# A change to a kernel

A Trainium2 kernel in raw Bass for eight cores. Each change is traced through the code before it is run; then its result is given, and at the end why.

## The inputs

From the reference program:

~~~python
kernel_name = 'mk_vit_tower_cls_d2_tok_img256_r4_586269'
~~~

The reference program's inputs, by name, type and shape, before any split over the cores:

~~~text
x: float32 [128, 64, 64, 3]
cls_tok: float32 [1, 1, 64]
L0_tok_fc0_w: float32 [3, 32]
L0_tok_fc0_b: float32 [32]
L0_tok_ln0_g: float32 [32]
L0_tok_ln0_b: float32 [32]
L0_tok_w1r: float32 [4, 32, 32, 12, 12]
L0_tok_w1i: float32 [4, 32, 32, 12, 12]
L0_tok_w2r: float32 [4, 32, 32, 12, 12]
L0_tok_w2i: float32 [4, 32, 32, 12, 12]
L0_tok_conv_w: float32 [4, 32, 32]
L0_tok_conv_b: float32 [4, 32]
L0_tok_ln_g: float32 [4, 32]
L0_tok_ln_b: float32 [4, 32]
L0_tok_fc1_w: float32 [32, 128]
L0_tok_fc1_b: float32 [128]
L0_tok_fc2_w: float32 [128, 64]
L0_tok_fc2_b: float32 [64]
L0_tok_fc3_w: float32 [64, 1]
L0_tok_fc3_b: float32 [1]
L0_attn_w_qkv: float32 [192, 64]
L0_attn_w_proj: float32 [64, 64]
L0_attn_b_proj: float32 [64]
L0_attn_rel_bias: float32 [127]
L0_ffn_gamma: float32 [64]
L0_ffn_beta: float32 [64]
L0_ffn_Wr: float32 [64, 8]
L0_ffn_br: float32 [8]
L0_ffn_W1: float32 [8, 64, 128]
L0_ffn_b1: float32 [8, 128]
L0_ffn_W2: float32 [8, 128, 64]
L0_ffn_b2: float32 [8, 64]
L1_attn_t: float32 [4]
L1_attn_w_qkv: float32 [64, 384]
L1_attn_mem_kv: float32 [2, 4, 32, 4]
L1_attn_w_out: float32 [128, 64]
L1_attn_b_out: float32 [64]
L1_attn_g_out: float32 [64]
L1_attn_g_pre: float32 [64]
L1_ffn_W1: float32 [64, 256]
L1_ffn_b1: float32 [256]
L1_ffn_Wg: float32 [256, 8]
L1_ffn_bg: float32 [8]
L1_ffn_Wd: float32 [8, 256, 64]
L1_ffn_bd: float32 [8, 64]
~~~

## The kernel

This version passes the check below. Parts that the changes do not touch are left out, as marked.

~~~python
from contextlib import ExitStack
import numpy as np
import concourse.bass as bass
from concourse import mybir
ALU = mybir.AluOpType
ACT = mybir.ActivationFunctionType
AX = mybir.AxisListType
F32 = mybir.dt.float32
BF16 = mybir.dt.bfloat16
F16 = mybir.dt.float16
SIDE = 64
CH = 32
LAYERS = 4
# ... lines 14 to 18 left out
CHUNK = 512
QCOLS = WJ * QI * SIDE
NCH = QCOLS // CHUNK
HALF_NCH = NCH // 2
VAR_ROWS = HALF_NCH * WQ
COPIES = 4
EPS = 1e-5
SK = 2 * KX
XROWS = NCH * 3 * WQ
# ... lines 28 to 32 left out
W_SCALE = 64.0
MIX_SCALE = 1.0 / 8
INV_SCALE = W_SCALE / MIX_SCALE
# ... lines 36 to 75 left out
def token_tower(nc, io, nq, bank, sem, sb, dram, tok):
    SLOTS = (LAYERS + 1) * nq
    FORWARD = LAYERS * nq
    HALF = MODES // 2
    spec_dram = dram("spec_dram", [nq, RK, 4 * VCOLS], F32)
    rstd_dram = dram("rstd_dram", [2, VAR_ROWS, COPIES, CHUNK], F32)
# ... lines 82 to 93 left out
    col_sum = sb("col_sum", [128, NCH * WQ], F32)
    bias_in = sb("bias_in", [128, LAYERS + 1], F32)
    bias = sb("bias", [128, LAYERS + 1], F32)
    gain = sb("gain", [128, LAYERS + 1], F32)
    shift = sb("shift", [128, LAYERS + 1], F32)
    STACK = 3 * CH
    fc1_w = sb("fc1_w", [STACK, 128], F16)
    fc1_b = sb("fc1_b", [128, 1], F32)
    fc2_w = sb("fc2_w", [128, 2 * 64], F16)
    fc2_b = sb("fc2_b", [128, 1], F32)
    fc3_sel = sb("fc3_sel", [128, 2 * 16 * 32], F16)
    fc3_b = sb("fc3_b", [64, 1], F32)
    mix_w = [sb(f"mix_w{n}", [128, MODES * CH], F32) for n in range(2)]
    w_fold = sb("w_fold", [128, MODES * CH // 8], F32)
    hidden = [sb(f"hidden{n}", [128, 2 * QCOLS], F16) for n in range(nq)]
    x_in = hidden[nq - 1][0:XROWS, 0:2 * CHUNK].bitcast(F32)
    x16 = [hidden[nq - 1][0:XROWS, (2 + 2 * n) * CHUNK:(4 + 2 * n) * CHUNK] for n in range(2)]
    DEVS = 11
    dev = sb("dev", [128, DEVS * CHUNK], F32)
    rows = sb("rows", [128, QCOLS], F32)
    SQ = 2
    squares = sb("squares", [128, SQ * CHUNK], F32)
    spec_y = sb("spec_y", [128, 2 * CH * 2 * SK], F16)
    half_inv = [sb(f"half_inv{n}", [SK * QI, 2 * CH * SIDE], F16) for n in range(2)]
    mixed_in = sb("mixed_in", [96, VCOLS], F32)
    mixed = sb("mixed", [96, 2 * VCOLS], F16)
    spec = sb("spec", [128, MODES * QI], F32)
    variants = sb("variants", [128, MODES * NV * QI], F32)
    stage = sb("stage", [128, MODES * QI], F32)
    VARS = 64
# ... lines 124 to 130 stand in the diff
    rows16, spare16 = rows[:].bitcast(F16), last_w[:].bitcast(F16)
    H1, H1_PAIRS, H2 = 4, 8, 4
    hidden1_full = [rows[:, b * CHUNK:(b + 1) * CHUNK] for b in range(H1)]
    halves = [rows16[:, b * CHUNK:(b + 1) * CHUNK] for b in range(2 * H1, QCOLS * 2 // CHUNK)]
    halves += [spec_y[:, b * CHUNK:(b + 1) * CHUNK] for b in range(2 * CH * 2 * SK // CHUNK)]
    after_stacks = 2 * WQ * 2 * CHUNK
    halves += [spare_w[:].bitcast(F16)[:, after_stacks + b * CHUNK:after_stacks + (b + 1) * CHUNK] for b in range(2)]
    hidden1 = [halves[2 * b:2 * b + 2] for b in range(H1_PAIRS)]
    hidden2_full = [last_w[:, b * CHUNK:(b + 1) * CHUNK] for b in range(H2)]
    hidden2 = [[spare16[:, (2 * H2 + 2 * b + e) * CHUNK:(2 * H2 + 2 * b + e + 1) * CHUNK] for e in range(2)]
               for b in range(H2)]
    logits = last_w[:, 4 * H2 * CHUNK // 2:(4 * H2 + 2) * CHUNK // 2]
    tok_rows = last_w[:, (4 * H2 + 2) * CHUNK // 2:(4 * H2 + 2) * CHUNK // 2 + 2 * SIDE]
    STACKS, UNIT = 3, 2 * CHUNK
    EARLY_UNITS = 2
    UNITS = QCOLS // UNIT
    stacked = [place[:].bitcast(F16)[0:STACK, n * WQ * UNIT:(n + 1) * WQ * UNIT]
               for place, n in ((spare_w, 0), (spare_w, 1), (variants, 0))]
    fc0_w = half_inv[1][0:XROWS, 0:2 * NCH * 128]
    raw = {}
    for place, group in ((dev, (("fc0_w", XROWS, NCH * 128),)),
                         (spec_y[:].bitcast(F32), (("conv_w", 128, LAYERS * 128), ("fc1_w", STACK, 128),
                                                   ("fc2_w", 128, 64), ("fc3_sel", 128, 16 * 32)))):
        at = 0
        for name, p, cols in group:
# ... lines 156 to 165 left out
    names = ("first_in norm_in late_in early_step fc0_ready late_step weights0_in weights1_in fold_w centered vary_done vary_act vary_dve spec_stored "
             "mixed_loaded mixed_high mixed_split tok_stored x_loaded x_high x_split "
             "inv_half_ps inv_half_high inv_half conv_done dev_ready square_ready var_added "
             "var_read rstd_step rstd_ready rstd_stored cls_stored normed gelu_done "
# ... lines 170 to 174 left out
    scale_in = [sem(f"scale_in{n}") for n in range(SCALES)]
# ... lines 176 to 186 left out
             + [(fc1_b[:], "fc1_b"), (fc2_b[:], "fc2_b"), (fc3_b[:], "fc3_b")]}
    n_loads = {group: 16 * len(v) for group, v in loads.items()}
    def half_view(g, part, f):
        return half_inv[g % 2][:].rearrange("p (h x e j) -> p h e x j", h=2, x=WQ * 4, e=8)[:, part, 2 * f:2 * f + 2]
    def rows_view(part, f):
        return rows16.rearrange("p (h a w c) -> p h w a c", h=2, a=2, w=WJ)[:, part, 4 * f:4 * f + 4]
    def spec_y_view(part, f):
        return spec_y[:].rearrange("p (h e c k) -> p h c e k", h=2, k=KX, c=CH)[:, part, 8 * f:8 * f + 8]
    def mix_out(f):
        return inv_ps[f % 2][:, f // 2 * KX * NV * QI:(f // 2 + 1) * KX * NV * QI]
    def has_inverse(g):
        return nq <= g < SLOTS
    def has_forward(g):
        return 0 <= g < FORWARD
    def has_last_modes(g):
        return g == FORWARD - 1
    def conv_bank(g, t):
        return conv_ps[t % 2 if g <= FORWARD + 1 else 0]
    def dev_chunk(g, t):
        n = (NCH * g + t) % DEVS
        return dev[:, n * CHUNK:(n + 1) * CHUNK]
    TURN_AT = {4: 0, 5: 1, 6: 2}
    FORWARD_W_AT = 3
    VARY_AT = {4: 0, 5: 1}
    INVERSE_AT = 6
# ... lines 212 to 219 stand in the diff
    WEIGHT_PIECES = 4
    STACK_AT = {2: (0, 3), 4: (1, 0), 5: (1, 1), 7: (1, 2)}
    PAIRS = NCH * WQ // 2
    CONV_STEPS, LATE_STEPS = 5, 11
    FC2_LAG, FC3_LAG = 3, 5
    HEAD_SLOTS = PAIRS + FC3_LAG
    def pairs_at(t):
        return range(HEAD_SLOTS * t // NCH, HEAD_SLOTS * (t + 1) // NCH)
    FC2_BEFORE = pairs_at(INVERSE_AT)[0] - FC2_LAG
    FOLDS = 6
    MIX_FILLS = KY // 4
    MIX_ORDER = (0, 2, 1)
    def sp_program(sp):
        def load_x(g):
            if g >= 1:
                sp.wait_ge(s["x_split"], g)
            sp.dma_start(x_in, io["x"][g]).then_inc(s["x_loaded"], 16)
        def load_weights(layer, piece):
            n = MODES * CH // WEIGHT_PIECES
            sp.dma_start(mix_w[layer % 2][:, piece * n:(piece + 1) * n], io["mix_w"][layer][:, piece * n:(piece + 1) * n]
                         ).then_inc(s[f"weights{layer % 2}_in"], 16)
        def store_rstd(g, half):
            sp.wait_ge(s["rstd_ready"], 2 * g + half + 1)
            if g > 0:
                sp.wait_ge(s["normed"], NCH * (g - 1) + HALF_NCH * (half + 1))
            for k in range(COPIES):
                sp.dma_start(rstd_dram[half][:, k].rearrange("r (u e) -> u r e", e=VARS), rstd[half][:]
                             ).then_inc(s["rstd_stored"], 16)
        def load_scale(n):
            g, t = divmod(n, NCH)
            half, c = divmod(t, HALF_NCH)
            sp.wait_ge(s["rstd_stored"], 16 * COPIES * (2 * g + half + 1))
            if n >= SCALES:
                sp.wait_ge(s["normed"], n + 1 - SCALES)
            sp.dma_start(scale[n % SCALES][:], rstd_dram[half, c * WQ:(c + 1) * WQ].rearrange(
                "q k x -> (q k) x").unsqueeze(1).to_broadcast([WQ * COPIES, CH // COPIES, CHUNK])).then_inc(scale_in[n % SCALES], 16)
# ... lines 256 to 271 left out
        def stack(i, k):
            n = UNITS * i + k
            sp.wait_ge(s["h_ready"], NCH * FORWARD + 2 * (n + 1))
            if n == 0:
                sp.wait_ge(s["mix_done"], MIX_FILLS * (FORWARD - nq))
            if n == EARLY_UNITS:
                sp.wait_ge(s["mix_done"], MIX_FILLS * FORWARD)
# ... lines 279 to 294 left out
        for g in range(-1, SLOTS):
            if g + 3 < nq:
                load_x(g + 3)
            if g == FORWARD + 1:
                stack(0, EARLY_UNITS)
            for t in range(NCH):
# ... lines 301 to 304 left out
                if 0 <= NCH * g + t + AHEAD < NCH * SLOTS:
                    load_scale(NCH * g + t + AHEAD)
# ... lines 307 to 314 left out
                if t == TOKENS_AT and g > FORWARD + 1:
                    store_tokens(g - FORWARD - 2)
                if g >= FORWARD and t in STACK_AT:
                    ahead, k = STACK_AT[t]
                    i = g - FORWARD - 1 + ahead
# ... lines 320 to 324 left out
    def pe_program(pe):
        def inverse_w(g, f):
            gd = g - nq
            if f == 0:
# ... lines 329 to 332 left out
                else:
                    pe.wait_ge(s["mix_act"], MIX_FILLS * FORWARD)
                    pe.wait_ge(s["fc2_act"], FC2_BEFORE)
            if f >= 2:
                pe.wait_ge(s["inv_half"], D_FILLS * gd + f - 1)
            mv = mixed[:].rearrange("p (e o m) -> p e o m", e=2, o=8)
            for j in range(2):
                mm = product(inv_ps[f % 2][0:SK * QI, j * 256:(j + 1) * 256],
                             lambda e: mv[:, e, 2 * f + j, :],
                             lambda e: inv_w[:, e * 256:(e + 1) * 256])
            mm.then_inc(s["inv_half_ps"], 1)
        def add_var(g, t):
            pe.wait_ge(s["square_ready"], 8 * g + t + 1)
            if (g, t) == (0, 0):
                pe.wait_ge(s["norm_in"], n_loads["norm_in"])
            half, n = divmod(t, HALF_NCH)
            if n == 0 and g > 0:
                pe.wait_ge(s["var_read"], 2 * g + half - 1)
            for x in range(2):
                row = x * VAR_ROWS + n * WQ
                for j in range(4):
                    c = (t % SQ) * CHUNK + j * 2 * VARS + x * VARS
                    mm = nc.tensor.matmul(var_ps[half][CH * j:CH * (j + 1), :],
                                          mean_sel[:, CH - WQ - row:2 * CH - WQ - row], squares[:, c:c + VARS],
                                          start=(n == 0 and x == 0), stop=(n == HALF_NCH - 1 and x == 1))
            mm.then_inc(s["var_added"], 1)
        def convolve(g, t):
            P, i = divmod(g, nq)
# ... lines 361 to 367 stand in the diff
                        lambda e: x16[g % 2][:, e * CHUNK:(e + 1) * CHUNK]).then_inc(s["conv_done"], 1)
            else:
                if (g, t) == (nq, 0):
                    pe.wait_ge(s["late_step"], CONV_STEPS)
                pe.wait_ge(s["h_ready"], 8 * (g - nq) + t + 1)
                product(conv_bank(g, t)[:],
                        lambda e: conv_w[:, (e * LAYERS + P - 1) * 128:(e * LAYERS + P) * 128],
                        lambda e: hidden[i][:, e * QCOLS + t * CHUNK:e * QCOLS + (t + 1) * CHUNK],
                        stop=False)
        def conv_modes(g, t):
            if g < nq:
                return
            if t == 0:
                pe.wait_ge(s["inv_half"], D_FILLS * (g - nq + 1))
            hv = half_inv[g % 2][:].rearrange("p (e m j) -> p e j m", e=2, j=WJ)
            for j in range(2):
                wj = 2 * t + j
                mm = product(conv_bank(g, t)[:, j * 256:(j + 1) * 256],
                             lambda e: hv[:, e, wj],
                             lambda e: inv_y[:, e * 256:(e + 1) * 256],
                             start=False, stop=(j == 1))
            mm.then_inc(s["conv_done"], 1)
        def turn(g, f):
            if (g, f) == (0, 0):
                pe.wait_ge(s["late_in"], n_loads["late_in"])
# ... lines 393 to 450 left out
        def head(i, pairs):
            def fc1(v):
                t, half = divmod(v, 2)
                n = UNITS * i + t // 2
                if half == 0 and t % 2 == 0:
                    pe.wait_ge(stacked_in[n % STACKS], stack_loads * (n // STACKS + 1))
                if v == 0 and i == 0:
                    pe.wait_ge(s["late_step"], LATE_STEPS)
                    pe.wait_ge(s["fy_taken"], A_FILLS * FORWARD)
                for e in range(2):
                    q = 2 * half + e
                    if PAIRS * i + v >= 1:
                        pe.wait_ge(s["fc1_act"], 2 * (PAIRS * i + v) - 1 + e)
                    c = q * UNIT + t % 2 * CHUNK
                    nc.tensor.matmul(turn_ps[e][:], fc1_w[:], stacked[n % STACKS][:, c:c + CHUNK],
                                     start=True, stop=True).then_inc(s["fc1_done"], 1)
            def fc2(v):
                pe.wait_ge(s["low1"], 2 * (PAIRS * i + v + 1))
                if PAIRS * i + v >= 2:
                    pe.wait_ge(s["fc2_act"], PAIRS * i + v - 1)
                if i == 0 and v == FC2_BEFORE:
                    pe.wait_ge(s["inv_half"], D_FILLS * (SLOTS - nq))
                for n, (a, b) in enumerate(PASSES):
                    for e in range(2):
                        mm = nc.tensor.matmul(inv_ps[v % 2][64 * e:64 * e + 64, :], fc2_w[:, a * 64:(a + 1) * 64],
                                              hidden1[(2 * v + e) % H1_PAIRS][b][:], start=(n == 0), stop=(n == 2))
                mm.then_inc(s["fc2_done"], 1)
            def fc3(v):
# ... lines 479 to 484 stand in the diff
                    for k in range(2):
                        pr = v + k
                        mm = nc.tensor.matmul(logit_ps[32 * k:32 * k + 32, :],
                                              fc3_sel[:, (a * 16 + pr) * 32:(a * 16 + pr + 1) * 32],
                                              hidden2[pr % H2][b][:], start=(v == 0 and n == 0),
                                              stop=(v == PAIRS - 2 and n == 2))
                mm.then_inc(s["fc3_done"], 1)
            for v in pairs:
                if FC2_LAG <= v < PAIRS + FC2_LAG:
                    fc2(v - FC2_LAG)
                if FC3_LAG < v < PAIRS + FC3_LAG and (v - FC3_LAG) % 2 == 1:
                    fc3(v - FC3_LAG - 1)
                if v < PAIRS:
                    fc1(v)
        def turn_tokens(i):
            pe.wait_ge(s["logit_taken"], i + 1)
            for a in range(2):
                for j in range(2):
                    c = j * 256 + a * 128
                    o = (a * 2 + j) * 128
                    mm = nc.tensor.transpose(logit_ps[:, o:o + 128], logits[:, c:c + 128], ident[:])
            mm.then_inc(s["tok_turned"], 1)
        pe.wait_ge(s["first_in"], n_loads["first_in"])
        nc.tensor.matmul(bias_ps[:, 0:LAYERS + 1], center[:], bias_in[:], start=True, stop=True
# ... lines 509 to 515 left out
        for g in range(-1, SLOTS):
            following = g + 1 < SLOTS
            for t in range(NCH):
# ... lines 519 to 521 left out
                if following and t + 1 < NCH:
# ... lines 523 to 526 left out
                if following:
                    add_var(g + 1, t)
                    if t + 1 < NCH:
# ... lines 530 to 538 left out
                    turn(g, TURN_AT[t])
                if t == INVERSE_AT and has_inverse(g + 2):
                    inverse_w(g + 2, 2)
                    inverse_w(g + 2, 3)
                if g > FORWARD:
                    if t == 0 and g > FORWARD + 1:
                        turn_tokens(g - FORWARD - 2)
                    head(g - FORWARD - 1, pairs_at(t))
            if g + 2 < SLOTS:
                convolve(g + 2, 0)
                conv_modes(g + 2, 0)
            if has_forward(g):
                turn(g, T_FILLS - 1)
            if has_forward(g - 1):
                for n in range(MIX_FILLS if has_last_modes(g - 1) else 1):
                    mix(g - 1, n, 0)
                    mix(g - 1, n, 1)
        turn_tokens(nq - 2)
        head(nq - 1, range(HEAD_SLOTS))
        turn_tokens(nq - 1)
    def act_program(act):
        def half_high(g, f):
            if f == 0:
                act.wait_ge(s["conv_done"], 8 * (g - 1))
            act.wait_ge(s["inv_half_ps"], D_FILLS * (g - nq) + f + 1)
# ... lines 564 to 574 stand in the diff
            if (g, t) == (0, 0):
                act.wait_ge(s["norm_in"], n_loads["norm_in"])
            act.wait_ge(s["normed"], 8 * g + t + 1)
            chunk = dev_chunk(g, t)
            act.activation(chunk, chunk, ACT.Gelu if 1 <= P < LAYERS else ACT.Identity,
                           bias=shift[:, P:P + 1], scale=gain[:, P:P + 1]
                           ).then_inc(s["gelu_done"], 1)
            act.wait_ge(s["gelu_done"], 8 * g + t + 1)
            act.activation(hidden[i][:, t * CHUNK:(t + 1) * CHUNK], chunk, ACT.Copy
                           ).then_inc(s["h_high"], 1)
        def turn_high(g, f):
            if f == 0 and g > 0:
                act.wait_ge(s["fy_done"], A_FILLS * g)
            act.wait_ge(s["turned_high"], T_FILLS * g + f + 1)
            act.activation(rows_view(0, f), turn_ps[0][:].bitcast(F16).rearrange(
                "p (w a c) -> p w a c", w=4, a=2), ACT.Copy).then_inc(s["turn_act"], 1)
        def spec_y_high(g, f):
            if (g, f) == (0, 0):
                act.wait_ge(s["late_step"], LATE_STEPS)
            if f == 0 and g > 0:
                act.wait_ge(s["fw_done"], B_FILLS * g)
            act.wait_ge(s["fy_done"], A_FILLS * g + f + 1)
            act.activation(spec_y_view(0, f), turn_ps[f % 2][:, 0:8 * 2 * SK].rearrange(
                "p (c e k) -> p c e k", c=8, k=KX), ACT.Copy).then_inc(s["fy_high"], 1)
        def take_variants(g, h):
# ... lines 600 to 602 left out
            act.activation(vary_v[:, 1, 1, h * HALF:(h + 1) * HALF], ps, ACT.Copy, scale=sign[:, 0:1]
                           ).then_inc(s["vary_act"], 1)
        def take_mix(g, f):
# ... lines 606 to 608 left out
            act.activation(stage_v[:, f], mix_out(f).rearrange("p (k g n) -> p k g n", k=KX, n=QI),
                           ACT.Copy, scale=MIX_SCALE).then_inc(s["mix_act"], 1)
        def head(i, pairs):
            def gelu1(u):
# ... lines 613 to 615 left out
                act.activation(hidden1_full[u % H1], turn_ps[u % 2][:], ACT.Gelu, bias=fc1_b[:],
                               scale=1 / W_SCALE).then_inc(s["fc1_act"], 1)
            def gelu2(v):
# ... lines 619 to 621 left out
                act.activation(hidden2_full[v % H2], inv_ps[v % 2][:], ACT.Gelu, bias=fc2_b[:],
                               scale=1 / W_SCALE).then_inc(s["fc2_act"], 1)
# ... lines 624 to 630 left out
        for g in range(-1, SLOTS):
            for t in range(NCH):
# ... lines 633 to 635 left out
                if t == INVERSE_AT + 1 and has_inverse(g + 2) and g <= FORWARD:
# ... lines 637 to 640 left out
                if g + 1 < SLOTS and t + 1 < NCH:
# ... lines 642 to 648 left out
                        take_mix(g - 2, MIX_ORDER[n])
                if t in VARY_AT and has_forward(g - 1):
                    take_variants(g - 1, VARY_AT[t])
                if t in TURN_AT and has_forward(g):
                    turn_high(g, TURN_AT[t])
                if t == INVERSE_AT and has_inverse(g + 2) and g > FORWARD:
                    half_high(g + 2, 2)
                    half_high(g + 2, 3)
                if g > FORWARD:
                    head(g - FORWARD - 1, pairs_at(t))
            if has_forward(g):
                turn_high(g, T_FILLS - 1)
            if has_forward(g - 1) and has_last_modes(g - 1):
                for f in MIX_ORDER:
                    take_mix(g - 1, f)
            if g + 2 < SLOTS:
                square(g + 2, 0)
        head(nq - 1, range(HEAD_SLOTS))
    def dve_program(dve):
        def root_op(g, half, k):
            n = 2 * g + half
            root = rstd[half][:]
            if k == 0:
                dve.wait_ge(s["var_added"], HALF_NCH * (n + 1))
                dve.tensor_scalar(var_eps[:], var_ps[half], EPS, None, ALU.add).then_inc(s["var_read"], 1)
# ... lines 674 to 695 stand in the diff
            dve.tensor_tensor(half_view(g, 1, f), inv_ps[f % 2][0:SK * QI, :].rearrange(
                "p (e x j) -> p e x j", e=2, x=WQ * 4), half_view(g, 0, f), ALU.subtract
                              ).then_inc(s["inv_half"], 1)
        def deviation(g, t):
            P = g // nq
            dve.wait_ge(s["conv_done"], 8 * g + t + 1)
            if NCH * g + t >= DEVS:
                dve.wait_ge(s["h_ready"], NCH * g + t + 1 - DEVS)
# ... lines 704 to 714 stand in the diff
            dve.wait_ge(s["turned_low"], T_FILLS * g + f + 1)
            dve.tensor_copy(rows_view(1, f), turn_ps[1][:].bitcast(F16).rearrange(
                "p (w a c) -> p w a c", w=4, a=2)).then_inc(s["turn_dve"], 1)
        def spec_y_low(g, f):
            dve.wait_ge(s["fy_high"], A_FILLS * g + f + 1)
            dve.tensor_tensor(spec_y_view(1, f), turn_ps[f % 2][:, 0:8 * 2 * SK].rearrange(
                "p (c e k) -> p c e k", c=8, k=KX), spec_y_view(0, f), ALU.subtract
                              ).then_inc(s["fy_taken"], 1)
        def take_spectra(g, f):
            sv = spec[:].rearrange("p (q k m e) -> p k m q e", q=KY, k=KX, m=2)
            ks = B_SETS[f]
            dve.wait_ge(s["fw_done"], B_FILLS * g + f + 1)
            pv = inv_ps[f][:, 0:len(ks) * 2 * RK].rearrange(
                "p (k m r q) -> p k m r q", m=2, r=2, q=KY)
            for e in range(2):
                for r in range(2):
                    cp = dve.tensor_copy(
                        sv[64 * r:64 * r + 64, ks[0]:ks[-1] + 1, :, :, e],
                        pv[64 * e:64 * e + 64, :, :, r, :])
            cp.then_inc(s["fw_taken"], 1)
        def take_variants(g, h):
            ps = inv_ps[1][:, 0:HALF * QI].rearrange("p (m n) -> p m n", n=QI)
            dve.wait_ge(s["vary_done"], 4 * g + 2 * h + 2)
            dve.tensor_copy(vary_v[:, 1, 0, h * HALF:(h + 1) * HALF], ps)
            dve.tensor_scalar(vary_v[:, 0, 1, h * HALF:(h + 1) * HALF], ps, sign[:, 1:2], None, ALU.mult
# ... lines 740 to 760 left out
        def take_logits(i):
# ... lines 762 to 764 left out
            dve.tensor_scalar(logits[0:64, :], logit_ps[0:64, :], 1 / W_SCALE, fc3_b[:], ALU.mult, ALU.add
                              ).then_inc(s["logit_taken"], 1)
        def take_tokens(i):
# ... lines 768 to 770 left out
            for j in range(2):
                cp = dve.tensor_copy(
                    tok_rows.rearrange("p (a t j h e) -> p j a h t e", a=2, t=NCH, j=2, h=2)[:, j],
                    logit_ps[:].rearrange("p (a j h x) -> p j a h x", a=2, j=2, h=4)[:, j, :, 0:2, 0:2 * NCH].rearrange(
                        "p a h (t e) -> p a h t e", e=2))
            cp.then_inc(s["tok_ready"], 1)
        def fold_step(name, sem, count, k):
# ... lines 778 to 782 left out
            if k == 0:
                op = dve.tensor_reduce(sums, wv, AX.X, ALU.add)
            elif k == 1:
# ... lines 786 to 789 left out
        def high_weights(w, name):
            return dve.tensor_scalar(w[:, 0:w.shape[1] // 2], raw[name], W_SCALE, None, ALU.mult)
        def low_weights(w, name):
            half = w.shape[1] // 2
            return dve.scalar_tensor_tensor(out=w[:, half:], in0=raw[name], scalar=W_SCALE, in1=w[:, 0:half],
                                            op0=ALU.mult, op1=ALU.subtract)
        def late_weights(t):
# ... lines 797 to 800 left out
            elif t == 3:
                dve.wait_ge(s["late_step"], 3)
                high_weights(conv_w[:], "conv_w").then_inc(s["late_step"], 1)
            elif t == 4:
                dve.wait_ge(s["late_step"], 4)
                low_weights(conv_w[:], "conv_w").then_inc(s["late_step"], 1)
            elif t == 5:
                dve.tensor_scalar(fc1_w[:], raw["fc1_w"], W_SCALE, None, ALU.mult).then_inc(s["late_step"], 1)
                dve.wait_ge(s["late_step"], CONV_STEPS + 1)
                low = slice(2 * CH, STACK)
                dve.scalar_tensor_tensor(out=fc1_w[low, :], in0=raw["fc1_w"][low, :], scalar=W_SCALE,
                                         in1=fc1_w[low, :], op0=ALU.mult, op1=ALU.subtract
                                         ).then_inc(s["late_step"], 1)
            else:
                w, name = ((fc2_w, "fc2_w"), (fc3_sel, "fc3_sel"))[t - 6]
                high_weights(w[:], name).then_inc(s["late_step"], 1)
                dve.wait_ge(s["late_step"], CONV_STEPS + 2 * (t - 5) + 1)
                low_weights(w[:], name).then_inc(s["late_step"], 1)
        dve.wait_ge(s["first_in"], n_loads["first_in"])
        for k in range(3):
            fold_step("fc0_w", "early_step", 0, k)
        dve.wait_ge(s["early_step"], 3)
        high_weights(fc0_w, "fc0_w").then_inc(s["early_step"], 1)
        dve.wait_ge(s["early_step"], 4)
        low_weights(fc0_w, "fc0_w").then_inc(s["fc0_ready"], 1)
        dve.wait_ge(s["bias_ps"], 1)
        dve.tensor_copy(bias[:], bias_ps[:, 0:LAYERS + 1]).then_inc(s["early_step"], 1)
        dve.wait_ge(s["early_step"], 5)
        def root_ops(g, t, lo, hi):
            of, half = (g, 1) if t < HALF_NCH else (g + 1, 0)
            if 0 <= of < SLOTS:
                for k in ROOT_AT[t % HALF_NCH][lo:hi]:
                    root_op(of, half, k)
        deviation(0, 0)
# ... lines 835 to 842 stand in the diff
                    half_low(g + 2, 0)
                    half_low(g + 2, 1)
                if t == INVERSE_AT + 1 and has_inverse(g + 2) and g <= FORWARD:
                    half_low(g + 2, 2)
                    half_low(g + 2, 3)
                if t == FORWARD_W_AT + 1 and has_forward(g - 1):
                    take_spectra(g - 1, 1)
                root_ops(g, t, 0, 2)
                if 1 <= t < A_FILLS and has_forward(g - 1):
                    spec_y_low(g - 1, t)
                if t == HALF_NCH - 1 and following:
                    root_op(g + 1, 0, 0)
                if following and t + 1 < NCH:
                    deviation(g + 1, t + 1)
                if t == 0 and has_forward(g - 1):
                    spec_y_low(g - 1, 0)
                root_ops(g, t, 2, 4)
                if t == FORWARD_W_AT and has_forward(g - 1):
                    take_spectra(g - 1, 0)
                if t in VARY_AT and has_forward(g - 1):
                    take_variants(g - 1, VARY_AT[t])
                if t in TURN_AT and has_forward(g):
                    turn_low(g, TURN_AT[t])
                root_ops(g, t, 4, 6)
                if g == 0:
                    late_weights(t)
                if t == INVERSE_AT and has_inverse(g + 2) and g > FORWARD:
                    half_low(g + 2, 2)
                    half_low(g + 2, 3)
                if g > FORWARD:
                    if t == 0 and g > FORWARD + 1:
                        take_logits(g - FORWARD - 2)
                    if t == 1 and g > FORWARD + 1:
                        take_tokens(g - FORWARD - 2)
                    head(g - FORWARD - 1, pairs_at(t))
# ... lines 878 to 881 left out
            if g == FORWARD + 1:
                dve.wait_ge(s["mix_done"], MIX_FILLS * FORWARD)
# ... lines 884 to 891 left out
    def pool_program(pool):
        def center_weights(layer, piece, part):
# ... lines 894 to 897 left out
            if part == 0:
                pool.wait_ge(s[f"weights{layer % 2}_in"], 16 * WEIGHT_PIECES * (layer // 2 + 1))
                if 4 * layer + piece > 0:
                    pool.wait_ge(s["centered"], 4 * layer + piece)
                pool.tensor_tensor(fold, wv[:, :, 0:16], wv[:, :, 16:32], ALU.add).then_inc(s["fold_w"], 1)
            elif part < 5:
                w = 16 >> part
                pool.wait_ge(s["fold_w"], b + part)
                pool.tensor_tensor(fold[:, :, 0:w], fold[:, :, 0:w], fold[:, :, w:2 * w], ALU.add
                                   ).then_inc(s["fold_w"], 1)
            elif part == 5:
                pool.wait_ge(s["fold_w"], b + 5)
                pool.tensor_tensor(fold[:, :, 0:1], fold[:, :, 0:1],
                                   sign[:, 2:3].unsqueeze(2).to_broadcast([128, n, 1]), ALU.mult
                                   ).then_inc(s["fold_w"], 1)
            elif part == 6:
                pool.wait_ge(s["fold_w"], b + 6)
                pool.tensor_tensor(wv, wv, fold[:, :, 0:1].to_broadcast([128, n, CH]), ALU.subtract
                                   ).then_inc(s["centered"], 1)
        def split_mixed(g):
            gd = g - nq
            pool.wait_ge(s["mixed_loaded"], 16 * (gd + 1))
            if gd > 0:
                pool.wait_ge(s["inv_half_ps"], D_FILLS * gd)
            pool.tensor_tensor(mixed[:, 0:VCOLS], mixed_in[:], sign[0:96, 3:4].to_broadcast([96, VCOLS]),
                               ALU.mult).then_inc(s["mixed_high"], 1)
# ... lines 924 to 929 stand in the diff
            pool.tensor_tensor(state[:, QCOLS + t * CHUNK:QCOLS + (t + 1) * CHUNK],
                               dev_chunk(g, t),
                               state[:, t * CHUNK:(t + 1) * CHUNK], ALU.subtract
                               ).then_inc(s["h_ready"], 1)
        def head(i, pairs):
            for u in range(2 * pairs[0], 2 * pairs[-1] + 2):
                if u < 2 * PAIRS:
                    pool.wait_ge(s["high1"], 32 * i + u + 1)
                    pool.tensor_tensor(hidden1[u % H1_PAIRS][1], hidden1_full[u % H1], hidden1[u % H1_PAIRS][0],
                                       ALU.subtract).then_inc(s["low1"], 1)
        def split_x(g):
            pool.wait_ge(s["x_loaded"], 16 * (g + 1))
            if g >= 2:
                pool.wait_ge(s["conv_done"], 8 * (g - 1))
            pair = x16[g % 2]
            pool.tensor_tensor(pair[:, 0:CHUNK], x_in, sign[0:XROWS, 3:4].to_broadcast([XROWS, CHUNK]),
                               ALU.mult).then_inc(s["x_high"], 1)
            pool.wait_ge(s["x_high"], g + 1)
            pool.tensor_tensor(pair[:, CHUNK:2 * CHUNK], x_in, pair[:, 0:CHUNK], ALU.subtract
                               ).then_inc(s["x_split"], 1)
        pool.wait_ge(s["first_in"], n_loads["first_in"])
        split_x(0)
        split_x(1)
        for g in range(-1, SLOTS):
# ... lines 954 to 960 stand in the diff
                    piece, part = divmod(2 * t, NCH)
                    center_weights(layer, 2 * quad + piece, part)
                    center_weights(layer, 2 * quad + piece, part + 1)
                if g > FORWARD:
                    head(g - FORWARD - 1, pairs_at(t))
            if g + 3 < nq:
                split_x(g + 3)
        head(nq - 1, range(HEAD_SLOTS))
    return s, sp_program, pe_program, act_program, dve_program, pool_program
D = 64
SEQ = SIDE + 1
HEADS, HD = 8, 8
WIN = 64
EXPERTS = 8
HID = 128
LHEADS, LHD, MEM = 4, 32, 4
KEYS = SEQ + MEM
CORES = 8
IMAGES = 128
PER_CORE = IMAGES // CORES
ROWS = 104
def tail_constants(rows):
    c = {}
    c["head_rows"] = np.kron(np.eye(HEADS), np.ones((HD, 1)))
# ... lines 985 to 989 left out
def token_transformer(nc, io, bank, sem, sb, tower_done, tokens, out):
    NIMG = tokens.shape[0] // SEQ
    NTOK = NIMG * SEQ
    NT = NTOK // ROWS
# ... lines 994 to 1000 left out
    seed = sb("tok_seed", [ROWS, NT], mybir.dt.int32)
# ... lines 1002 to 1018 left out
    W = {}
# ... lines 1020 to 1360 left out
    def act_program(act):
# ... lines 1362 to 1368 left out
        for k in SPLITS:
            nc.scalar.activation(W[k], W[k], ACT.Copy, scale=W_SCALE).then_inc(s["w_scaled"], 1)
# ... lines 1371 to 1399 left out
        for u in range(nu):
# ... lines 1401 to 1409 left out
            nc.scalar.activation(hid32[u % RING][:, 0:n], bank[u % 2][:, 0:n], ACT.Gelu,
                                 bias=W["b_b1"][:, e:e + 1], scale=1 / W_SCALE).then_inc(s["hid_act"], 1)
# ... lines 1412 to 1446 left out
        for u in range(2 * len(CHUNKS)):
# ... lines 1448 to 1451 left out
            nc.scalar.activation(area[2 + half][:, cols], bank[u % 2][:, 0:n], ACT.Gelu,
                                 bias=W["d_b1"][:, half:half + 1], scale=1 / W_SCALE).then_inc(s["hid_act"], 1)
# ... lines 1454 to 1461 left out
    def dve_program(dve, dry=False):
# ... lines 1463 to 1478 left out
        def inverse_root(v, r):
            link(lambda: V.tensor_scalar(seed[:], v.bitcast(mybir.dt.int32), 1, None, ALU.logical_shift_right))
            link(lambda: V.tensor_scalar(r.bitcast(mybir.dt.int32), seed[:], -1.0, float(0x5F3759DF),
                                         ALU.mult, ALU.add))
            for _ in range(3):
# ... lines 1484 to 1486 left out
                link(lambda: V.scalar_tensor_tensor(out=r, in0=st[4], scalar=1.5, in1=r,
                                                    op0=ALU.add, op1=ALU.mult))
        def layer_norm(dst, src, spare):
            link(lambda: V.tensor_reduce(st[0], src, AX.X, ALU.add))
# ... lines 1491 to 1493 left out
            link(lambda: V.tensor_reduce(st[1], spare, AX.X, ALU.add))
            link(lambda: V.tensor_scalar(st[1], st[1], 1.0 / D, EPS, ALU.mult, ALU.add))
# ... lines 1496 to 1500 left out
        def rms_norm(dst, src, spare, gain):
            link(lambda: V.tensor_tensor(spare, src, src, ALU.mult))
            link(lambda: V.tensor_reduce(st[1], spare, AX.X, ALU.add))
            link(lambda: V.tensor_scalar(st[1], st[1], 1e-24, None, ALU.max))
            inverse_root(st[1], st[2])
            link(lambda: V.tensor_scalar(st[2], st[2], float(D) ** 0.5, None, ALU.mult))
# ... lines 1507 to 1519 left out
        def soft(n):
# ... lines 1521 to 1525 left out
            link(lambda: V.scalar_tensor_tensor(out=L, in0=bank[n % 2][:].rearrange("p (h k) -> p h k", h=HEADS),
                                                scalar=HD ** -0.5, in1=rel, op0=ALU.mult, op1=ALU.add))
# ... lines 1528 to 1537 left out
        def norm(n):
# ... lines 1539 to 1541 left out
            link(lambda: V.tensor_reduce(z, L, AX.X, ALU.add))
# ... lines 1543 to 1572 left out
        link(lambda: V.tensor_scalar(lg, bank[3][0:NIMG, 0:HEADS], HD ** -0.5, W["a_rel1"][:, 0:1],
                                     ALU.mult, ALU.add))
# ... lines 1575 to 1581 left out
        link(lambda: V.tensor_reduce(zs, ez, AX.X, ALU.add))
        link(lambda: V.tensor_scalar(z8, em, zs, None, ALU.mult))
        link(lambda: V.tensor_tensor(z8, z8, p, ALU.add))
# ... lines 1585 to 1591 left out
        def add_rows(g, bias, target, done, ps):
# ... lines 1593 to 1595 left out
            link(lambda: V.tensor_tensor(r, r, t3(bank[g % 2][0:ROWS, 0:n * D]), ALU.add))
            do(lambda: V.tensor_tensor(r, r, wide_row(bias, n), ALU.add), done)
# ... lines 1598 to 1604 left out
        link(lambda: V.tensor_tensor(xv, xv, wide_row(W["b_beta"], NT), ALU.add))
# ... lines 1606 to 1613 left out
        def first_max(oh, values, m):
            link(lambda: V.tensor_reduce(m, values, AX.X, ALU.max))
            link(lambda: V.tensor_tensor(tmp, values, bc(m, EXPERTS), ALU.is_equal))
            link(lambda: V.tensor_scalar(oh, en, -float(EXPERTS), None, ALU.add))
# ... lines 1618 to 1620 left out
        def route_in(bias):
            link(lambda: V.tensor_tensor(L, t3(bank[2][0:ROWS, 0:NE], EXPERTS), wide_row(bias, NT), ALU.add))
# ... lines 1623 to 1625 left out
        link(lambda: V.scalar_tensor_tensor(out=L, in0=one1, scalar=-3.0e38, in1=L, op0=ALU.mult, op1=ALU.add))
# ... lines 1627 to 1630 left out
        link(lambda: V.tensor_scalar(st[0], small[0:ROWS, 0:NT], 1.0, None, ALU.add))
        link(lambda: V.reciprocal(st[0], st[0]))
        link(lambda: V.tensor_scalar(st[0], st[0], 1 / W_SCALE, None, ALU.mult))
# ... lines 1634 to 1636 left out
        link(lambda: V.tensor_tensor(wgt, wgt, tmp, ALU.add))
        do(lambda: V.engine_nop(), "route_done")
        def combine(t, ps, taken, yv=yv):
            w = work[0:ROWS, (t % 2) * 512:(t % 2 + 1) * 512]
            do(lambda: V.tensor_tensor(t3(w), t3(ps[0:ROWS, :]), bc(wgt[:, t], D), ALU.mult), "y_taken")
            wait("y_taken", taken)
            do(lambda: V.tensor_reduce(yv[:, t], w.rearrange("p (e d) -> p d e", e=EXPERTS), AX.X, ALU.add),
# ... lines 1644 to 1649 left out
        link(lambda: V.tensor_tensor(h[:], h[:], y, ALU.add))
# ... lines 1651 to 1671 left out
        def q_norm(f):
            qv, m = q_parts(f)
            wait("q_exp", f + 1)
            link(lambda: V.tensor_reduce(m, qv, AX.X, ALU.add))
# ... lines 1676 to 1686 left out
        def contexts(n):
# ... lines 1688 to 1690 left out
            link(lambda: V.tensor_reduce(z, src, AX.X, ALU.add))
# ... lines 1692 to 1710 left out
        for g in range(NG):
            n = min(8, NT - 8 * g)
            wait("w_ps", g + 1)
            do(lambda: V.tensor_tensor(xv[:, 8 * g:8 * g + n], t3(bank[g % 2][0:ROWS, 0:n * D]),
                                       wide_row(W["c_bout"], n), ALU.add), "w_taken")
        wait("w_taken", NG)
        link(lambda: V.tensor_tensor(h[:], h[:], y, ALU.add))
        rms_norm(xv, xv, yv, W["c_gout"])
        link(lambda: V.tensor_tensor(h[:], h[:], x[:], ALU.add))
# ... lines 1720 to 1731 left out
        link(lambda: V.tensor_reduce(st[0], L, AX.X, ALU.add))
        link(lambda: V.reciprocal(st[0], st[0]))
        link(lambda: V.tensor_scalar(st[0], st[0], 1 / W_SCALE, None, ALU.mult))
# ... lines 1735 to 1742 left out
        do(lambda: V.tensor_tensor(h[:], h[:], y_last, ALU.add), "stage_done")
# ... lines 1744 to 1779 left out
def lay_out(inp, nq, core):
# ... lines 1781 to 1784 left out
    io['x'] = np.ascontiguousarray(x.transpose(0, 4, 5, 3, 1, 2).reshape(nq, 12, NCH, CHUNK)
# ... lines 1786 to 1790 left out
    fc0 = np.zeros((NCH, 12, NCH, 128), np.float32)
    for t in range(NCH):
        fc0[t, :, t] = blockdiag(f['L0_tok_fc0_w'], WQ)
    io['fc0_w'] = fc0.reshape(XROWS, NCH * 128)
# ... lines 1795 to 1847 left out
def build(nc, io, out, nq):
    with ExitStack() as ctx:
        bank = [ctx.enter_context(nc.psum_tensor(f"bank{n}", [128, CHUNK], F32)) for n in range(8)]
# ... lines 1851 to 1854 left out
        with ExitStack() as first:
            tower = token_tower(
                nc, io, nq, bank, sem, lambda n, sh, dt: first.enter_context(nc.sbuf_tensor(n, sh, dt)),
# ... lines 1858 to 1864 left out
        rest = token_transformer(
            nc, io, bank, sem, lambda n, sh, dt: ctx.enter_context(nc.sbuf_tensor(n, sh, dt)), tower_done,
# ... lines 1867 to 1901 left out
~~~

## The check

Each version is built for the chip and then run in the instruction-level simulator with its race detector on. The run must end, and the outputs must be finite and agree with the reference within bounds. A version can fail by a data race, a semaphore race, a deadlock, NaN or inf, wrong values, a read of memory that it has not written, or a refusal by the build. The simulator fills memory that was never written with NaN and refuses most reads of bytes that still belong to an earlier tile.

## Change 1, to the kernel above

~~~diff
--- before.py
+++ after.py
@@ -124,7 +124,6 @@
     var_eps = sb("var_eps", [128, VARS], F32)
     rstd = [sb(f"rstd{n}", [128, VARS], F32) for n in range(2)]
     newton = sb("newton", [128, VARS], F32)
-    seed = newton[:].bitcast(mybir.dt.int32)
     SCALES = 3
     scale = [sb(f"scale{n}", [128, CHUNK], F32) for n in range(SCALES)]
     last_w, spare_w = mix_w[(LAYERS - 1) % 2], mix_w[LAYERS % 2]
@@ -212,8 +211,8 @@
     MIX_AT = {(0, 1): ((1, 0),), (1, 0): ((1, 1),), (1, 1): ((2, 0),), (2, 0): ((2, 1),)}
     TAKE_MIX_AT = {1: (0, 1), 2: (2,)}
     SPLIT_AT = 4
-    ROOT_OPS = 12
-    ROOT_AT = (range(1, 7), range(7, 12), (), ())
+    ROOT_OPS = 10
+    ROOT_AT = (range(1, 7), range(7, 10), (), ())
     STORE_AT = {HALF_NCH - 2: 0, NCH - 2: 1}
     AHEAD = SCALES - 1
     MODES_AT, TOKENS_AT = 2, 3
@@ -361,7 +360,9 @@
             if P == 0 and t == 0:
                 pe.wait_ge(s["x_split"], g + 1)
             if 8 * g + t >= 2:
-                pe.wait_ge(s["dev_ready"], 8 * g + t - (1 if t == 0 or g <= FORWARD + 1 else 0))
+                taken = 8 * g + t - (1 if t == 0 or g <= FORWARD + 1 else 0)
+                pe.wait_ge(s["dev_ready"], taken)
+                pe.wait_ge(s["square_ready"], taken)
             if P == 0:
                 product(conv_bank(g, t)[:],
                         lambda e: fc0_w[:, (e * NCH + t) * 128:(e * NCH + t + 1) * 128],
@@ -479,6 +480,7 @@
                 pe.wait_ge(s["low2"], PAIRS * i + v + 2)
                 if v == 0 and i == 0:
                     pe.wait_ge(s["dev_ready"], NCH * (FORWARD + 2))
+                    pe.wait_ge(s["square_ready"], NCH * (FORWARD + 2))
                 if v == 0 and i > 0:
                     pe.wait_ge(s["tok_ready"], i)
                 for n, (a, b) in enumerate(PASSES):
@@ -564,11 +566,14 @@
             act.activation(half_view(g, 0, f), inv_ps[f % 2][0:SK * QI, :].rearrange(
                 "p (e x j) -> p e x j", e=2, x=WQ * 4), ACT.Copy).then_inc(s["inv_half_high"], 1)
         def square(g, t):
-            act.wait_ge(s["dev_ready"], 8 * g + t + 1)
+            P = g // nq
+            act.wait_ge(s["conv_done"], 8 * g + t + 1)
+            if (g, t) == (0, 0):
+                act.wait_ge(s["early_step"], 5)
             if 8 * g + t >= SQ:
                 act.wait_ge(s["var_added"], 8 * g + t + 1 - SQ)
             act.activation(squares[:, (t % SQ) * CHUNK:(t % SQ + 1) * CHUNK],
-                           dev_chunk(g, t), ACT.Square
+                           conv_bank(g, t)[:], ACT.Square, bias=bias[:, P:P + 1], scale=1 / W_SCALE
                            ).then_inc(s["square_ready"], 1)
         def gelu_high(g, t):
             P, i = divmod(g, nq)
@@ -674,22 +679,26 @@
                 return
             if k == 1:
                 dve.wait_ge(s["var_read"], n + 1)
-                op = dve.tensor_scalar(seed, var_eps[:].bitcast(mybir.dt.int32), 1, None, ALU.logical_shift_right)
+                if g > 0:
+                    dve.wait_ge(s["rstd_stored"], 16 * COPIES * (n - 1))
+                op = dve.tensor_scalar(root.bitcast(mybir.dt.int32), var_eps[:].bitcast(mybir.dt.int32), -0.5,
+                                       float(0x5F1FFFF9), ALU.mult, ALU.add)
             else:
                 dve.wait_ge(s["rstd_step"], (ROOT_OPS - 2) * n + k - 1)
-            if k == 2:
-                if g > 0:
-                    dve.wait_ge(s["rstd_stored"], 16 * COPIES * (n - 1))
-                op = dve.tensor_scalar(root.bitcast(mybir.dt.int32), seed, -1.0, float(0x5F3759DF),
-                                       ALU.mult, ALU.add)
-            elif k in (3, 6, 9):
+            if k in (2, 5):
                 op = dve.tensor_tensor(newton[:], root, root, ALU.mult)
-            elif k in (4, 7, 10):
-                op = dve.scalar_tensor_tensor(out=newton[:], in0=newton[:], scalar=-0.5, in1=var_eps[:],
+            elif k == 3:
+                op = dve.scalar_tensor_tensor(out=newton[:], in0=newton[:], scalar=-0.703952253, in1=var_eps[:],
                                               op0=ALU.mult, op1=ALU.mult)
-            elif k in (5, 8, 11):
-                op = dve.scalar_tensor_tensor(out=root, in0=newton[:], scalar=1.5, in1=root,
-                                              op0=ALU.add, op1=ALU.mult)
+            elif k in (4, 9):
+                op = dve.scalar_tensor_tensor(out=root, in0=newton[:], scalar=1.681914091 if k == 4 else 1.875,
+                                              in1=root, op0=ALU.add, op1=ALU.mult)
+            elif k == 6:
+                op = dve.tensor_tensor(newton[:], newton[:], var_eps[:], ALU.mult)
+            elif k == 7:
+                op = dve.tensor_scalar(var_eps[:], newton[:], 0.375, -1.25, ALU.mult, ALU.add)
+            elif k == 8:
+                op = dve.tensor_tensor(newton[:], newton[:], var_eps[:], ALU.mult)
             op.then_inc(s["rstd_ready" if k == ROOT_OPS - 1 else "rstd_step"], 1)
         def half_low(g, f):
             dve.wait_ge(s["inv_half_high"], D_FILLS * (g - nq) + f + 1)
@@ -704,11 +713,6 @@
             dve.tensor_scalar(dev_chunk(g, t), conv_bank(g, t)[:],
                               1 / W_SCALE, bias[:, P:P + 1], ALU.mult, ALU.add
                               ).then_inc(s["dev_ready"], 1)
-        def normalize(g, t):
-            n = NCH * g + t
-            dve.wait_ge(scale_in[n % SCALES], 16 * (n // SCALES + 1))
-            d = dev_chunk(g, t)
-            dve.tensor_tensor(d, d, scale[n % SCALES][:], ALU.mult).then_inc(s["normed"], 1)
         def turn_low(g, f):
             if f == 0 and g > 0:
                 dve.wait_ge(s["fy_done"], A_FILLS * g)
@@ -835,8 +839,6 @@
         for g in range(-1, SLOTS):
             following = g + 1 < SLOTS
             for t in range(NCH):
-                if g >= 0:
-                    normalize(g, t)
                 if t == NCH - 1 and following:
                     root_op(g + 1, 1, 0)
                 if t == INVERSE_AT and has_inverse(g + 2):
@@ -924,6 +926,12 @@
             pool.wait_ge(s["mixed_high"], gd + 1)
             pool.tensor_tensor(mixed[:, VCOLS:], mixed_in[:], mixed[:, 0:VCOLS], ALU.subtract
                                ).then_inc(s["mixed_split"], 1)
+        def normalize(g, t):
+            n = NCH * g + t
+            pool.wait_ge(scale_in[n % SCALES], 16 * (n // SCALES + 1))
+            pool.wait_ge(s["dev_ready"], n + 1)
+            d = dev_chunk(g, t)
+            pool.tensor_tensor(d, d, scale[n % SCALES][:], ALU.mult).then_inc(s["normed"], 1)
         def low_h(g, t):
             pool.wait_ge(s["h_high"], 8 * g + t + 1)
             state = hidden[g % nq]
@@ -954,7 +962,11 @@
             layer, quad = divmod(g + 1, nq)
             for t in range(NCH):
                 if g >= 0:
-                    low_h(g, t)
+                    normalize(g, t)
+                    if t > 0:
+                        low_h(g, t - 1)
+                    if t == NCH - 1:
+                        low_h(g, t)
                 if t == SPLIT_AT and has_inverse(g + 2):
                     split_mixed(g + 2)
                 if layer < LAYERS and quad < 2:
~~~

### Trace

1. The hunks, in the diff's order.
 - `seed` (int32 view of `newton`) is removed.
 - `ROOT_OPS` goes 12 to 10, and `ROOT_AT` becomes (1..6, 7..9).
 - `convolve` names `taken` and adds a `square_ready` wait.
 - `fc3` adds `square_ready >= NCH * (FORWARD + 2)`.
 - `square` drops its `dev_ready` wait, waits on `conv_done` (and `early_step` once), and reads `conv_bank(g, t)` with bias and scale.
 - `root_op` gets new arithmetic on `rstd[half]`, `newton` and `var_eps`.
 - `normalize` leaves the Vector queue for Pool and gains a `dev_ready` wait. `low_h` on Pool runs one chunk later.

2. Root schedule. k=0 increments `var_read`, k=1..8 increment `rstd_step`, and k=9 increments `rstd_ready`. That is 8 per n, matching `(ROOT_OPS - 2) * n + k - 1`: k=2 waits 8n+1 and k=9 waits 8n+8. The slices [0:2], [2:4], [4:6] issue 1..6 at t%4=0 and 7..9 at t%4=1, so nothing is lost. The half-0 root of g+1 ends at t=5, before the scale for (g+1,0) is loaded at t=6.

3. Root buffers. k=1 writes `root` after `rstd_stored >= 16 * COPIES * (n - 1)`, so stores up to n-2 have landed; that is the last user of the same half. k=7 overwrites `var_eps` after k=6 is counted, and k=8 waits for k=7. The next k=0 comes after k=9, which had waited for k=8. No name still refers to `seed` in the printed lines of `token_tower`.

4. Root values. k=1 gives bits = 0x5F1FFFF9 - bits(v)/2. The fp32 integer arithmetic rounds by about 128 units in 2^23, a relative 1e-5. k=3 and k=4 give y(1.681914091 - 0.703952253 v y²), a tuned step with error below 1e-3. k=6..9 form r = v y² and y(1.875 + r(0.375r - 1.25)). At r=1 the factor is 1 and convergence is cubic, so the precision is sufficient.

5. Values in `square`. Square(conv/W_SCALE + bias[:, P]) equals the square of the deviation. Is `bias` written first? The first three folds make `early_step` 3, `high_weights` 4 and the bias copy 5, and Vector waits between them. `act.wait_ge(s["early_step"], 5)` at (0,0) closes it. A [128,1] SBUF bias and a PSUM input are legal on ScalarE.

6. Can PE overwrite a conv bank before both readers finish? For g <= FORWARD+1 the banks alternate. Index n waits for both counts at n-1, covering n-2. For g > FORWARD+1 and t>0 it waits n, covering n-1 in bank 0. The fc3 waits cover bank 1, last used at (FORWARD+1, 7).

7. Odd case: `convolve(FORWARD+3, 0)`, if nq=4. Bank 0 was last used by (FORWARD+2, 7), index n-1, yet `taken` is n-1. Formerly `add_var(g+1, 7)` waited for a square that had itself waited on `dev_ready`. That chain now proves only the ScalarE read. Does anything order the Vector read? With PAIRS=16 and HEAD_SLOTS=21, `pairs_at(7)` is 18..20. At v=20, `fc3(14)` waits `low2 >= 16`. Pair 15's low2 can only follow fc1(15), in slot 6. On Vector the printed `deviation(g + 1, t + 1)` at t=6 stands before `head(..., pairs_at(6))`. The body that increments low2 is left out, but the data dependence and Vector's FIFO queue place the deviation first, so the lost edge appears to be covered.

8. Pool `normalize`. It waits for `scale_in` and `dev_ready >= n+1`, both operands are in SBUF, and ScalarE waits `normed`. SP reuses a scale buffer after `normed >= n-2`. Reuse of a `dev` chunk waits on `h_ready`, which follows `h_high`, hence the gelu, hence `normed`. Closed.

9. Does the later `low_h` deadlock? At (g,t), deviation index n+9 (n=8g+t) needs `h_ready >= n-1`, that is low_h up to n-2, which Pool ran at t-1. Stack units need 8g+2 at t=4, 8g+4 at t=5 and 8g+6 at t=7; Pool supplies low_h(t-1) at t. In the groups that have turns (g < FORWARD), Pool's `normalize(t+1)` depends on a scale issued by SP at t-1 and not on ScalarE's slot t, so a turn waiting for one more chunk still progresses. No cycle is visible. The turn's own wait is left out.

10. Does `hidden[nq-1]` still protect x? ScalarE's `square(nq-1, 7)` waits for the group's last `conv_done` in the preceding iteration, before `gelu_high(nq-1, 0)`. That keeps the overwrite of `x16` after PE's reads.

11. Does PE's extra wait form a cycle? In late groups `convolve(g+1, t+1)` needs square (g+1,t). ScalarE runs it in slot t-1, needing only `conv_done` and an add_var two chunks back. No cycle.

12. Are the two readers of a conv bank ordered with each other? Vector: `dve.wait_ge(s["conv_done"], 8 * g + t + 1)`, then it reads `conv_bank(g, t)[:]`. ScalarE: `act.wait_ge(s["conv_done"], 8 * g + t + 1)`, then it reads the same bank, all 128 partitions, 512 columns. At (0,1) both waits are met by the same increment 2 and both engines read bank 1. At (8,3) both are released by 68, again on bank 1. At the last group's (g,7) both read bank 0. In `convolve`, apart from step 7's odd case, PE's waits order the next write after both, but neither reader waits for the other. The removed `dev_ready` wait did nothing for this bank before, since `square` then read SBUF. The Trainium skill's page "PSUM — Partial Sum Buffer" states that two engines on one bank and quadrant at once raise PSUM_COLLISION, reads against reads included, and that colliding reads mostly return wrong data. The other printed shared-bank reads are ordered: `half_low` waits `inv_half_high`, `spec_y_low` waits `fy_high`, and the turn copies use different banks.

13. Weighing. The root arithmetic, the counts, the Pool move and the bank reuse hold up. The remaining fault is the unordered ScalarE and Vector access to one PSUM bank for each chunk, released together by `conv_done`. It is likely to be met at the first chunks. Doubt remains because both accesses are reads, and a detector that looks only for pairs with a write would let them through. The forecast is a PSUM bank conflict, reported as a data race.

Verdict before the run: it fails with a data race (chance of passing: 46 in 100).

### Result

The version failed with a data race.

~~~text
PsumBankConflict: PSUM bank conflict (core 0): Activation READ(bank4) and the earlier DVE READ(bank4) both use PSUM bank 4, partitions 0-31, and nothing orders them: the earlier instruction is DVE instruction #7 and engine Activation is only synchronized with DVE instructions through #6.
Prior Instruction I-15621 : DVE TensorScalarPtr wait:S[conv_done]>=1 out=[dt.float32@dev_set:[[5632, 128], [1, 512]]] in=[dt.float32@bank4_set:[[512, 128], [1, 512]], 0.015625, dt.float32@bias_set:[[5, 128], [1, 1]]] op0=AluOpType.mult reverse0=False op1=AluOpType.add reverse1=False apply_transpose=False is_tensor_scalar_addr=False is_scalar_tensor_tensor=False is_tensor_tensor_scan=False negate_second_output=False  update:S[dev_ready]++1
Current Instruction I-12969 : ACT Activation wait:S[early_step]>=5 out=[dt.float32@squares_set:[[1024, 128], [1, 512]]] in=[dt.float32@bank4_set:[[512, 128], [1, 512]], dt.float32@bias_set:[[5, 128], [1, 1]], 0.015625, 0] func=ActivationFunctionType.Square  update:S[square_ready]++1
~~~

## Trying a fix

Step 12 found this fault. Bank 4 is `conv_bank(0, 0)`: DVE #7 is `deviation(0, 0)`, released by `conv_done>=1`. Activation's `early_step>=5` orders it only behind DVE #6, the bias copy. A repair makes each `square` follow its deviation through `dev_ready`, for every chunk.

~~~diff
--- before.py
+++ after.py
@@ -568,5 +568,5 @@
         def square(g, t):
             P = g // nq
-            act.wait_ge(s["conv_done"], 8 * g + t + 1)
+            act.wait_ge(s["dev_ready"], 8 * g + t + 1)
             if (g, t) == (0, 0):
                 act.wait_ge(s["early_step"], 5)
~~~

Each `dev_ready` count follows the Vector read and, through it, `conv_done`, so the two reads of a bank are ordered. PE's `square_ready` waits then cover both readers. This is the wait `square` had before the change. The new risk is a cycle with Pool's later `low_h`: deviation n+9 needs `h_ready >= n-1`, which Pool supplies one slot earlier, so none is visible. Left-out waits and a second hidden fault remain possible. Chance of passing: 84 in 100.

The patched version passed the check.

The run confirms that ordering each `square` behind its deviation removes the bank conflict, and that no cycle results in the simulator; no chip ran this version. The patch cures the fault and keeps the PSUM read, the new roots and the Pool `normalize`. It gives up any overlap of a chunk's square with its deviation. The `early_step` wait and PE's separate `dev_ready` waits beside `square_ready` are now redundant. The cycle argument leaned on left-out call order.

## Why change 1 failed

The deciding rule stands in the message and in the Trainium skill's PSUM page: two engines on one bank and quadrant collide, read against read included. Before the change `square` read `dev_chunk(g, t)` in SBUF behind `dev_ready`, so `square` never touched the conv bank. That page measured error 1004 and wrong data for overlapping reads, so a chip is exposed too; this kernel there is not run.

The trace in hindsight. The forecast was right, and step 12 decided it. One statement there is false: the removed wait "did nothing for this bank before". It ordered Vector's bank read before `square`, and through the `square_ready` wait in `add_var` before later PE writes, as step 7 itself says. Step 13's doubt, that a detector might let two reads through, is settled: it reports them. The patched version keeps the new root arithmetic, the Pool `normalize` and the bank read in `square`, and passes, which supports steps 2 to 5, 8 and 9 in the simulator. Steps 7, 9, 10 and 11 leaned partly on left-out lines. The edge that step 7 found lost is back in the patched version, since its `square` waits for `dev_ready` again, so that run does not test step 7's argument.

To carry over. When a change moves a ScalarE operand from an SBUF copy to the PSUM bank that Vector also reads, look for an order, by one wait or a chain of them, between the two readers themselves wherever they share a bank and a quadrant; a shared producer wait and a writer that waits for both do not order them.
